# A change to a kernel

A Trainium2 kernel in Tile for eight cores. Each change is traced through the code before it is run; then its result is given, and at the end why.

## The inputs

From the reference program:

~~~python
kernel_name = 'mk_xattn_ffn_d2_seqx_r4_a006cb'
~~~

The reference program's inputs, by name, type and shape, before any split over the cores:

~~~text
x: bfloat16 [4, 512, 512]
ctx_1024: bfloat16 [4, 512, 256]
fside_BxSx2_0: bfloat16 [4, 512, 2]
L0_xattn_Wq: bfloat16 [128, 256]
L0_xattn_bq: bfloat16 [128]
L0_xattn_Wk: bfloat16 [128, 256]
L0_xattn_bk: bfloat16 [128]
L0_ffn_gate_w: bfloat16 [8, 512]
L0_ffn_gate_proj: bfloat16 [8, 352, 512]
L0_ffn_up_proj: bfloat16 [8, 352, 512]
L0_ffn_down_proj: bfloat16 [8, 512, 352]
L1_xattn_Wq: bfloat16 [512, 512]
L1_xattn_Wkv: bfloat16 [256, 1024]
L1_xattn_Wout: bfloat16 [512, 512]
L1_xattn_bout: bfloat16 [512]
L1_ffn_Wg: bfloat16 [1408, 512]
L1_ffn_Wu: bfloat16 [1408, 512]
L1_ffn_Wd: bfloat16 [512, 1408]
L1_ffn_Wr: bfloat16 [8, 512]
L1_ffn_Ag: bfloat16 [8, 16, 512]
L1_ffn_Bg: bfloat16 [8, 1408, 16]
L1_ffn_Au: bfloat16 [8, 16, 512]
L1_ffn_Bu: bfloat16 [8, 1408, 16]
L1_ffn_Ad: bfloat16 [8, 16, 1408]
L1_ffn_Bd: bfloat16 [8, 512, 16]
~~~

## The kernel

This version passes the check below. Parts that the changes do not touch are left out, as marked.

~~~python
import numpy as np
import concourse.bass as bass
from concourse import mybir
BF = mybir.dt.bfloat16
FH = mybir.dt.float16
F32 = mybir.dt.float32
U32 = mybir.dt.uint32
A = mybir.AluOpType
AF = mybir.ActivationFunctionType
X = mybir.AxisListType.X
EPS = 1e-5
CORES = [list(range(8))]
FO = (0, 128, 224)
def input_shard_spec():
    return {
        "x": (("core_a", "core_b"), "hbm", None),
        "ctx_1024": (("core_a", "core_b"), None, None),
        "fside_BxSx2_0": (("core_a", "core_b"), None, None),
    }
def _const_table():
    f = 10000.0 ** (-np.arange(4, dtype=np.float64) / 4)
    fk = np.tile(np.concatenate([f, f]), (128, 1))
    iota8 = np.tile(np.arange(8), (128, 1))
    rows = (np.arange(128) >= 32).astype(np.float32)[:, None]
    return np.concatenate([fk, iota8, rows, np.eye(128)], axis=1).astype(np.float32)
def _slot_table():
    slots = np.tile(np.arange(128) - 1000.0, (128, 1))
    before = np.triu(np.ones((128, 128)), 1)
    return np.concatenate([slots, before], axis=1).astype(np.float16)
def kernel(tc, ins, outs):
    nc = tc.nc
    V, S, G, T, D = nc.vector, nc.scalar, nc.gpsimd, nc.tensor, nc.sync
    from contextlib import ExitStack
    es = ExitStack()
    with es:
        cst = es.enter_context(tc.sbuf_pool(name="cst", bufs=1))
        wrk = es.enter_context(tc.sbuf_pool(name="wrk", bufs=2))
# ... lines 38 to 40 left out
        def ct(shape, dt, name):
            return cst.tile(shape, dt, name=name)
        PB = {"s": 3, "gu": 2, "acc": 1, "aacc": 1, "av": 1}
        def bank(tag, name, shape=None, dt=F32):
            return ps.tile(shape or [128, 512], dt, name=name, tag=tag, bufs=PB[tag])
        RB = {"pe": 6, "rp": 2, "l12": 2, "l3": 2, "l4": 2}
        def r1k(name, tag, dt=FH, shape=None):
            return wrk.tile(shape or [128, 512], dt, name=name, tag=tag, bufs=RB[tag])
        TB = {"lT12": 4, "lT3": 2, "lT4": 4}
        ET = mybir.EngineType
# ... lines 51 to 60 left out
        slots, before = tab2[:, 0:128], tab2[:, 128:256]
# ... lines 62 to 69 left out
        S.dma_start(out=bqk[:, 0:1], in_=ins["L0_xattn_bq"].rearrange("(p o) -> p o", o=1))
        S.dma_start(out=bqk[:, 1:2], in_=ins["L0_xattn_bk"].rearrange("(p o) -> p o", o=1))
        S.dma_start(out=xt[0][:], in_=ins["x"][0, 0:128, :])
        S.dma_start(out=xt[1][:], in_=ins["x"][0, 128:256, :])
        S.dma_start(out=tab[:], in_=tab_d[:, :])
        S.dma_start(out=tab2[:], in_=tab2_d[:, :])
        S.dma_start(out=pos[:, 0:4, :], in_=ins["fside_BxSx2_0"][0].rearrange("(j p) c -> p j c", p=128))
        S.activation(out=warm[:], in_=mhalf[:], func=AF.Exp)
# ... lines 78 to 82 left out
        with nc.allow_non_contiguous_dma(reason="four-byte rows"):
# ... lines 84 to 88 left out
        rowm = tab[:, 16:17]
        identF = tab[:, 17:145]
        rw = ct([16, 512], BF, "rw")
        wkv = wrk.tile([128, 2, 1024], BF, name="wkv", tag="wkvo", bufs=1)
# ... lines 93 to 98 left out
        gT, uT, d01, d2 = [], [], [], []
        wqn = ct([128, 4, 512], BF, "wqn")
        boutb = ct([128, 512], BF, "boutb")
        bnat = [
            cst.tile([128, 8, 176], BF, name="bgn"),
            cst.tile([128, 8, 176], BF, name="bun"),
            cst.tile([128, 8, 64], BF, name="bdn"),
        ]
        for c in range(4):
            r = slice(c * 704, (c + 1) * 704)
            q = slice(c * 1024, (c + 1) * 1024)
            gT.append(w0w.tile([128, 4, 704], BF, name=f"gT{c}"))
            uT.append(w0w.tile([128, 4, 704], BF, name=f"uT{c}"))
            d01.append(w0w.tile([128, 2, 1024], BF, name=f"d01_{c}"))
            d2.append(w0w.tile([128, 1, 1024], BF, name=f"d2_{c}"))
# ... lines 114 to 124 left out
        identH = ct([128, 128], FH, "identH")
        identB = ct([128, 128], BF, "identB")
# ... lines 127 to 132 left out
        def rope_angles():
# ... lines 134 to 140 left out
            MAGIC = 12582912.0
# ... lines 142 to 148 left out
        def rope_tables():
            S.activation(out=sc[:], in_=kk1[:], func=AF.Sin)
            G.tensor_copy(C16[:], sc[:, 0].unsqueeze(3).to_broadcast([128, 6, 8, 2]))
            G.tensor_scalar(out=nS8[:], in0=sc[:, 1], scalar1=-1.0, scalar2=None, op0=A.mult)
        def ln_sums(src, nm):
            st = wrk.tile([128, 6], F32, name="st_" + nm, tag="st_" + nm, bufs=1)
            V.bn_stats(out=st[:], in_=src)
            return st
        def ln_stats(src, nm, st=None):
            st = st or ln_sums(src, nm)
            mv = wrk.tile([128, 2], F32, name="mv_" + nm, tag="mv_" + nm, bufs=1)
            ve = wrk.tile([128, 1], F32, name="ve_" + nm, tag="ve_" + nm, bufs=1)
            rs = wrk.tile([128, 1], F32, name="rs_" + nm, tag="rs_" + nm, bufs=1)
            V.bn_aggr(out=mv[:], in_=st[:])
            V.tensor_scalar_add(ve[:], mv[:, 1:2], EPS)
            G.tensor_tensor(out=rs[:], in0=ve[:], in1=mhalf[:], op=A.pow)
            return mv, rs
        def ln_apply(src, dst, stats):
            mv, rs = stats
            V.tensor_scalar(out=dst, in0=src, scalar1=mv[:, 0:1], scalar2=rs[:], op0=A.subtract, op1=A.mult)
        def layernorm(src, dst, nm):
            ln_apply(src, dst, ln_stats(src, nm))
        def top2(lg, nm):
            t8 = wrk.tile([128, 8], F32, name="t8" + nm, tag="t8" + nm[0])
            ix = wrk.tile([128, 8], U32, name="ix" + nm, tag="ix" + nm[0])
            ixf = wrk.tile([128, 2], F32, name="ixf" + nm, tag="ixf" + nm[0])
            oh = wrk.tile([128, 2, 8], F32, name="oh" + nm, tag="oh" + nm[0])
            V.max(out=t8[:], in_=lg)
            V.max_index(out=ix[:], in_max=t8[:], in_values=lg)
            V.tensor_copy(ixf[:], ix[:, 0:2])
            for s in range(2):
                V.tensor_scalar(out=oh[:, s, :], in0=iota8, scalar1=ixf[:, s : s + 1], scalar2=None, op0=A.is_equal)
            return t8, oh
        def transposed(src, nm, tag, eng, ltag):
            p = bank(tag, "tp" + nm, [128, 4, 128], FH)
            for k in range(4):
                T.transpose(p[:, k, :], src[:, k * 128 : (k + 1) * 128], identH[:])
            dst = wrk.tile([128, 4, 128], FH, name="lT" + nm, tag=ltag, bufs=TB[ltag])
            if eng is S:
                S.copy(dst[:], p[:])
            else:
                V.tensor_copy(dst[:], p[:])
            return dst
        gates = {}
        def gate_act(pg, F, tanh, key):
            g = gates[key] = wrk.tile([128, 2, 128], FH, name="ga", tag="ga", bufs=6)
            S.activation(
                out=g[:, 0:F], in_=pg[:, 0, 0:F], func=AF.Tanh if tanh else AF.Silu, scale=0.5 if tanh else 1.0
            )
        def gate_mul(pg, F, tanh, key):
            g = gates.pop(key)
            if tanh:
                V.scalar_tensor_tensor(
                    out=g[:, 0:F], in0=g[:, 0:F], scalar=1.0, in1=pg[:, 0, 0:F], op0=A.add, op1=A.mult
                )
            return g
        xr = [ct([128, 512], F32, f"xr{t}") for t in range(2)]
        l2T = []
        TANH = {(1, 0): False, (1, 1): False}
        CAP = 128
        marks, keys, picks = [], [], []
        selT = ct([128, 2, 8, 128], FH, "selT")
        flag0 = ct([1, 1], U32, "flag0")
        def select(kh, t, e4):
            es_ = slice(4 * e4, 4 * e4 + 4)
            V.tensor_tensor(
                out=selb[:, 0, t, es_],
                in0=slots.unsqueeze(1).to_broadcast([128, 4, 128]),
                in1=kh[:, es_].unsqueeze(2).to_broadcast([128, 4, 128]),
                op=A.is_equal,
            )
        def route0(t):
            p = bank("gu", "rt", [128, 8])
            for k in range(4):
                T.matmul(p[:], lhsT=l2T[t][:, k, :], rhs=rwT[:, k, 0:8], start=k == 0, stop=k == 3)
            yield
            lg = wrk.tile([128, 8], F32, name="lg", tag="lg")
            V.tensor_copy(lg[:], p[:])
            t8, oh = top2(lg[:], f"r{t}")
            picks.append((t8, oh))
            m = wrk.tile([128, 8], FH, name="m", tag="m")
            marks.append(m)
            V.tensor_tensor(out=m[:], in0=oh[:, 0, :], in1=oh[:, 1, :], op=A.add)
            yield
            p = bank("gu", "sl", [128, 8])
            T.matmul(p[:], lhsT=before, rhs=m[:], start=True, stop=t == 0)
            if t:
                T.matmul(p[:], lhsT=one[:].to_broadcast([128, 128]), rhs=marks[0][:], start=False, stop=True)
                pc = bank("gu", "cn", [1, 8])
                for i in range(2):
                    T.matmul(pc[:], lhsT=one[:], rhs=marks[i][:], start=i == 0, stop=i == 1)
            yield
            kh = wrk.tile([128, 8], FH, name="kh", tag="kh")
            keys.append(kh)
            V.scalar_tensor_tensor(out=kh[:], in0=m[:], scalar=-1000.0, in1=p[:], op0=A.mult, op1=A.add)
            select(kh, t, 0)
            yield
            select(kh, t, 1)
            if t:
                cmax = wrk.tile([1, 1], F32, name="cmax", tag="cmax")
                V.tensor_reduce(out=cmax[:], in_=pc[:], axis=X, op=A.max)
                V.tensor_scalar(out=flag0[:], in0=cmax[:], scalar1=float(CAP), scalar2=None, op0=A.is_gt)
            yield
            tw = weights(t)
            yield
            twh = wrk.tile([128, 8], FH, name="twh", tag="twh")
# ... lines 255 to 262 left out
        def weights(t):
            t8, oh = picks[t]
            w2 = wrk.tile([128, 2], F32, name="w2", tag="w2")
            ee = wrk.tile([128, 1], F32, name="ee", tag="ee")
            V.tensor_tensor(out=ee[:], in0=t8[:, 0:1], in1=t8[:, 1:2], op=A.subtract)
            S.activation(out=ee[:], in_=ee[:], func=AF.Tanh, scale=0.5)
            for k, sg in ((0, 0.5), (1, -0.5)):
                V.tensor_scalar(out=w2[:, k : k + 1], in0=ee[:], scalar1=sg, scalar2=0.5, op0=A.mult, op1=A.add)
            tw = wrk.tile([128, 8], F32, name="tw", tag="tw")
            V.tensor_scalar(out=tw[:], in0=oh[:, 0, :], scalar1=w2[:, 0:1], scalar2=None, op0=A.mult)
            V.scalar_tensor_tensor(out=tw[:], in0=oh[:, 1, :], scalar=w2[:, 1:2], in1=tw[:], op0=A.mult, op1=A.add)
            return tw
        def slots_T(t):
            p = bank("acc", "selp", [128, 8, 128], FH)
            for e in range(8):
                T.transpose(p[:, e, :], selb[:, 1, t, e, :], identH[:])
            (S.copy if t else V.tensor_copy)(selT[:, t], p[:])
        def dispatch(e4):
            for d in range(4):
                p = bank("gu" if e4 or d == 3 else "s", "xg")
                for t in range(2):
                    T.matmul(
                        p[:],
                        lhsT=l2[t][:, d * 128 : (d + 1) * 128],
                        rhs=selb[:, 0, t, 4 * e4 : 4 * e4 + 4, :].rearrange("p e s -> p (e s)"),
                        start=t == 0,
                        stop=t == 1,
                    )
                (S.copy if d % 2 else V.tensor_copy)(
                    xg[:, 4 * e4 : 4 * e4 + 4, d, :], p[:].rearrange("p (e s) -> p e s", e=4)
                )
                yield
        def overflow():
            f = nc.values_load(flag0[0:1, 0:1], engines=(ET.PE, ET.DVE, ET.Activation))
            with tc.If(f > 0):
                tws = [weights(t) for t in range(2)]
                for e in range(8):
                    sl = r1k("osl", "pe", FH, [128, 2, 2, 128])
                    for t in range(2):
                        k2 = wrk.tile([128, 1], F32, name="k2", tag="k2")
                        V.tensor_scalar_add(k2[:], keys[t][:, e : e + 1], -float(CAP))
                        V.tensor_scalar(out=sl[:, 0, t], in0=slots, scalar1=k2[:], scalar2=None, op0=A.is_equal)
                        V.tensor_scalar(
                            out=sl[:, 1, t], in0=sl[:, 0, t], scalar1=tws[t][:, e : e + 1], scalar2=None, op0=A.mult
                        )
                    p = bank("av", "ox", [128, 4, 128])
                    for d in range(4):
                        for t in range(2):
                            T.matmul(
                                p[:, d, :],
                                lhsT=l2[t][:, d * 128 : (d + 1) * 128],
                                rhs=sl[:, 0, t],
                                start=t == 0,
                                stop=t == 1,
                            )
                    xe = r1k("oxe", "pe", FH, [128, 4, 128])
                    V.tensor_copy(xe[:], p[:])
                    p = bank("av", "oT", [128, 2, 128], FH)
                    for t in range(2):
                        T.transpose(p[:, t, :], sl[:, 1, t], identH[:])
                    slT = r1k("oslT", "pe", FH, [128, 2, 128])
                    V.tensor_copy(slT[:], p[:])
                    hs = []
                    for c in range(3):
                        f0 = (e % 2) * 352 + FO[c]
                        pg = bank("av", "ogu", [128, 2, 128])
                        for gi, w in ((0, gT), (1, uT)):
                            for d in range(4):
                                T.matmul(
                                    pg[:, gi, :],
                                    lhsT=w[e // 2][:, d, f0 : f0 + 128],
                                    rhs=xe[:, d, :],
                                    start=d == 0,
                                    stop=d == 3,
                                )
                        g = r1k("og", "pe", BF, [128, 2, 128])
                        hs.append(g)
                        S.activation(out=g[:, 0], in_=pg[:, 0], func=AF.Silu)
                        V.scalar_tensor_tensor(
                            out=g[:, 1], in0=pg[:, 1], scalar=rowm if c == 2 else 1.0, in1=g[:, 0], op0=A.mult, op1=A.mult
                        )
                    y = bank("av", "oy")
                    for c in range(3):
                        T.matmul(y[:], lhsT=hs[c][:, 1], rhs=down_w(e, c), start=c == 0, stop=c == 2)
                    ye = r1k("oye", "pe", BF)
                    V.tensor_copy(ye[:], y[:])
                    for t in range(2):
                        y = bank("av", "oo")
                        T.matmul(y[:], lhsT=slT[:, t], rhs=ye[:], start=True, stop=True)
                        V.tensor_tensor(out=xr[t][:], in0=y[:], in1=xr[t][:], op=A.add)
        Kx = ct([128, 8, 512], FH, "Kx")
        Vx = ct([128, 4, 32, 17], BF, "Vx")
        Qz = []
        krx = [ct([128, 32, 32], FH, f"krx{j}") for j in range(2)]
        qrx = [ct([128, 32, 32], FH, f"qrx{t}") for t in range(2)]
        def rope_steps(p, j, dst):
            ra = r1k("ra", "rp")
            rb = r1k("rb", "rp")
            V.tensor_tensor(
                out=ra[:].rearrange("p (h d) -> p h d", h=32),
                in0=p[:].rearrange("p (h d) -> p h d", h=32),
                in1=C16[:, j].rearrange("p a b -> p (a b)").unsqueeze(1).to_broadcast([128, 32, 16]),
                op=A.mult,
            )
            yield
            pv = p[:].rearrange("p (h d two) -> p h d two", h=32, two=2)
            rv = rb[:].rearrange("p (h d two) -> p h d two", h=32, two=2)
            for o, s in ((0, nS8[:, j]), (1, S8[:, j])):
                V.tensor_tensor(
                    out=rv[:, :, :, o], in0=pv[:, :, :, 1 - o], in1=s.unsqueeze(1).to_broadcast([128, 32, 8]), op=A.mult
                )
            yield
            V.tensor_tensor(
                out=dst[:, :, 0:16],
                in0=ra[:].rearrange("p (h d) -> p h d", h=32),
                in1=rb[:].rearrange("p (h d) -> p h d", h=32),
                op=A.add,
            )
            yield
        LIMIT = 200.0
        kn = ct([128, 4, 32], BF, "kn")
        knm = ct([128, 1], BF, "knm")
        kmax = ct([1, 1], F32, "kmax")
        def norms(src, dst, square=True):
            if square:
                sq = r1k("sq", "rp", BF, [128, 32, 16])
                G.tensor_tensor(out=sq[:], in0=src[:, :, 0:16], in1=src[:, :, 0:16], op=A.mult)
            else:
                sq = src
            for w in (8, 4, 2):
                G.tensor_tensor(out=sq[:, :, 0:w], in0=sq[:, :, 0:w], in1=sq[:, :, w : 2 * w], op=A.add)
            G.tensor_tensor(out=dst, in0=sq[:, :, 0], in1=sq[:, :, 1], op=A.add)
        def top_norm(col, out, tag):
            p = bank(tag, "tn", [1, 128])
            T.matmul(p[:], lhsT=col, rhs=identB[:], start=True, stop=True)
            V.tensor_reduce(out=out, in_=p[:], axis=X, op=A.max)
        unsafe = {}
        def check(t, qs, tag):
            qn = wrk.tile([128, 1], BF, name="qn", tag="qn")
            qmax = wrk.tile([1, 1], F32, name="qmax", tag="qmax")
            V.tensor_reduce(out=qn[:], in_=qs[:], axis=X, op=A.max)
            yield
            top_norm(qn[:], qmax[:], tag)
            flag = unsafe[t] = wrk.tile([1, 1], U32, name="flag", tag="flag")
            V.tensor_scalar(
                out=flag[:], in0=qmax[:], scalar1=kmax[:], scalar2=LIMIT * LIMIT, op0=A.mult, op1=A.is_ge
            )
        def place_queries(t, tag, split=False):
            ps_ = [bank(tag, "qxp", [128, 4, 128], FH) for _ in range(2)]
            for g in range(8):
                T.transpose(
                    ps_[g // 4][:, g % 4, :], qrx[t][:, 4 * g : 4 * g + 4, :].rearrange("p h u -> p (h u)"), identH[:]
                )
            yield
            for gh in range(2):
                for i in range(4):
                    r = slice(32 * i, 32 * i + 32)
                    gs = slice(gh * 4, gh * 4 + 4)
                    if split and gh:
                        S.copy(Qz[t][r, gs, i, :], ps_[gh][r])
                    else:
                        V.tensor_copy(Qz[t][r, gs, i, :], ps_[gh][r])
                    if not split and i % 2:
                        yield
        def shift_queries(t, tag):
            f = nc.values_load(unsafe[t][0:1, 0:1], engines=(ET.PE, ET.DVE))
            with tc.If(f > 0):
                for g in range(8):
                    for i in range(4):
                        r = slice(32 * i, 32 * i + 32)
                        p = bank("s", "S")
                        T.matmul(p[:], lhsT=Qz[t][r, g, i, :], rhs=Kx[r, g, :], start=True, stop=True)
                        mx = wrk.tile([128, 1], F32, name="mx", tag="mx", bufs=4)
                        V.tensor_reduce(out=mx[:], in_=p[:], axis=X, op=A.max)
                        V.tensor_scalar(
                            out=qrx[t][:, 4 * g + i, 16:17], in0=mx[:], scalar1=-1.0 / 256, scalar2=None, op0=A.mult
                        )
                for _ in place_queries(t, tag):
                    pass
        def clear_keys():
            G.memset(Vx[:, :, :, 16:17], 1.0)
            for j in range(2):
                G.memset(krx[j][:, :, 17:32], 0.0)
                G.memset(krx[j][:, :, 16:17], 256.0)
        def clear_queries(t):
            Qz.append(wrk.tile([128, 8, 4, 128], FH, name=f"Qz{t}", tag=f"qz{t}", bufs=1))
            for g in range(8):
                tc.keep_in_program_order(G.memset(Qz[t][:, g], 0.0))
        def vals(j, tag="av"):
            p = bank(tag, "vv")
            for c in range(2):
                T.matmul(
                    p[:],
                    lhsT=ctxT[:, c, j * 128 : (j + 1) * 128],
                    rhs=wkv[:, c, 512:1024],
                    start=c == 0,
                    stop=c == 1,
                )
            S.copy(Vx[:, j, :, 0:16], p[:].rearrange("p (h d) -> p h d", h=32))
        kps = {}
        def keys_mm(j):
            p = kps[j] = bank("av" if j else "aacc", "kk")
            for c in range(2):
                T.matmul(
                    p[:],
                    lhsT=ctxT[:, c, j * 128 : (j + 1) * 128],
                    rhs=wkv[:, c, 0:512],
                    start=c == 0,
                    stop=c == 1,
                )
        def keys_t(j):
            p = bank("av" if j else "aacc", "kxp", [128, 8, 128], FH)
            for g in range(8):
                T.transpose(
                    p[:, g, :], krx[j % 2][:, 4 * g : 4 * g + 4, :].rearrange("p h u -> p (h u)"), identH[:]
                )
            S.copy(Kx[:, :, j * 128 : (j + 1) * 128], p[:])
        bgT = ct([128, 1408], BF, "bgT")
        buT = ct([128, 1408], BF, "buT")
        bdT = ct([128, 512], BF, "bdT")
        srts = {}
        NA = (11, 11, 4)
        def sort(n_):
            if True:
                src, na = bnat[n_], NA[n_]
                srts[n_] = wrk.tile([128, 11, 128], BF, name="srt", tag="srt", bufs=2)
                tc.keep_in_program_order(
                    G.tensor_copy(
                        srts[n_][:, 0:na, :].rearrange("p a (e r) -> p a e r", e=8),
                        src[:].rearrange("p e (a r) -> p a e r", a=na),
                    )
                )
        def lora_b():
            for n_, dst in enumerate((bgT, buT, bdT)):
                na = NA[n_]
                dv = dst[:].rearrange("p (q a) -> p a q", a=na)
                for a0 in range(0, na, 4):
                    an = min(4, na - a0)
                    p = bank("aacc", "bt", [128, 4, 128], BF)
                    for a in range(an):
                        T.transpose(p[:, a, :], srts[n_][:, a0 + a, :], identB[:])
                    yield
                    S.copy(dv[:, a0 : a0 + an, :], p[:, 0:an, :])
                    yield
                    yield
                if n_ == 0:
                    sort(2)
        GROUPS0, last_mm = [], [None]
        for e in range(0, 8, 2):
            GROUPS0 += [[(e, 0), (e, 1)], [(e + 1, 0), (e + 1, 1)], [(e, 2), (e + 1, 2)]]
        def down_w(e, c):
            q, o = e // 2, (e % 2) * 512
            return d01[q][:, c, o : o + 512] if c < 2 else d2[q][:, 0, o : o + 512]
        ct0, at0 = [], [0]
        def ffn0():
            N = len(GROUPS0)
            pgs, hws, ys, yes, outb = {}, {}, {}, {}, []
            for k in range(N + 4):
                at0[0] = k
                if k < N:
                    pg = pgs[k] = bank("s", "gu0", [128, 2, 2, 128])
                    for gi, w in ((0, gT), (1, uT)):
                        for fi, (e, c) in enumerate(GROUPS0[k]):
                            f0 = (e % 2) * 352 + FO[c]
                            for d in range(4):
                                T.matmul(
                                    pg[:, gi, fi, :],
                                    lhsT=w[e // 2][:, d, f0 : f0 + 128],
                                    rhs=xg[:, e, d, :],
                                    start=d == 0,
                                    stop=d == 3,
                                )
                        if gi == 1:
                            gate_act(pg, 2, False, ("f0", k))
                        yield
                if 1 <= k <= N:
                    i = k - 1
                    sg = gate_mul(pgs[i], 2, False, ("f0", i))
                    hws[i] = wrk.tile([128, 2, 128], BF, name="hw", tag="hw", bufs=4)
                    V.scalar_tensor_tensor(
                        out=hws[i][:],
                        in0=pgs[i][:, 1],
                        scalar=rowm if GROUPS0[i][0][1] == 2 else 1.0,
                        in1=sg[:],
                        op0=A.mult,
                        op1=A.mult,
                    )
                if 3 <= k < N + 3:
                    i = k - 3
                    for fi, (e, c) in enumerate(GROUPS0[i]):
                        if c == 0:
                            ys[e] = bank("gu", "yo")
                        T.matmul(ys[e][:], lhsT=hws[i][:, fi, :], rhs=down_w(e, c), start=c == 0, stop=c == 2)
                        if c == 2:
                            yes[e] = wrk.tile([128, 512], BF, name="ye", tag="ye", bufs=3)
                            (S.copy if e % 2 else V.tensor_copy)(yes[e][:], ys[e][:])
                if k >= 4 and GROUPS0[k - 4][0][1] == 2:
                    if not outb:
                        outb += [bank("acc", "out0"), bank("aacc", "out1")]
                    for t in range(2):
                        for e, _ in GROUPS0[k - 4]:
# ... lines 564 to 566 left out
                yield
            V.tensor_tensor(out=xr[0][:], in0=outb[0][:], in1=xr[0][:], op=A.add)
            ct0.append(ln_stats(xr[0][:], "c0"))
            V.tensor_tensor(out=xr[1][:], in0=outb[1][:], in1=xr[1][:], op=A.add)
        ans = {}
        def att_prep(t, prep):
            l3 = r1k(f"l3_{t}", "l3")
            if t:
                st = ln_stats(xr[t][:], f"c{t}")
                for _ in range(6):
                    yield
            else:
                st = ct0[0]
                keep_warm(4, "acc")
                yield
                yield
            ln_apply(xr[t][:], l3[:], st)
            if t == 0:
                V.tensor_reduce(out=knm[:], in_=kn[:].rearrange("p j h -> p (j h)"), axis=X, op=A.max)
            yield
            yield
            G.tensor_tensor(out=xr[t][:], in0=xr[t][:], in1=boutb[:], op=A.add)
            p = bank(prep, f"tpc{t}", [128, 4, 128], FH)
            for k in range(4):
                T.transpose(p[:, k, :], l3[:, k * 128 : (k + 1) * 128], identH[:])
            if t == 0:
                top_norm(knm[:], kmax[:], "av")
                keep_warm(2, "acc")
            l3T = wrk.tile([128, 4, 128], FH, name=f"lTc{t}", tag="lT3", bufs=2)
            V.tensor_copy(l3T[:], p[:])
            yield
            yield
            yield
            p = bank(prep, "qq")
            for d in range(4):
                T.matmul(p[:], lhsT=l3T[:, d, :], rhs=wqn[:, d, :], start=d == 0, stop=d == 3)
            if t == 0:
                keep_warm(6, "acc")
            yield
            yield
            rope = rope_steps(p, 4 + t, qrx[t])
            next(rope)
            yield
            next(rope)
            qs = wrk.tile([128, 32], BF, name="qs", tag="qs")
            if t == 0:
                sq = r1k("sq", "pe", BF, [128, 32, 16])
                S.activation(out=sq[:], in_=p[:].rearrange("p (h d) -> p h d", h=32), func=AF.Square)
                norms(sq, qs[:], square=False)
            yield
            for _ in rope:
                yield
            if t == 1:
                norms(qrx[t], qs[:])
            yield
            yield from place_queries(t, prep, split=t == 0)
            if t:
                yield
                yield
            yield from check(t, qs, prep)
            yield
        done = [0]
        def att_units():
            pes, avs = {}, {}
            def values(n):
                t, u = n // 32, n % 32
                g, j = u // 4, u % 4
                if u == 0:
                    ans[t] = r1k(f"an{t}", "l3")
                anv = ans[t][:].rearrange("p (h d) -> p h d", h=32)
                if u % 16 == 0:
                    avs[g // 4] = bank("av", f"av{t}", [128, 16, 17])
                av, pe = avs[g // 4], pes.pop(n)
                for i in range(4):
                    h = 4 * g + i
                    T.matmul(
                        av[:, h % 16, :],
                        lhsT=pe[:, i * 128 : (i + 1) * 128],
                        rhs=Vx[:, j, h, :],
                        start=(h % 16 == 0 and j == 0),
                        stop=j == 3,
                        skip_group_check=True,
                    )
                if u % 16 == 15:
                    gh = u // 16
                    rd = wrk.tile([128, 16], F32, name="rd", tag="rd")
                    V.reciprocal(out=rd[:], in_=av[:, :, 16])
                    V.tensor_tensor(
                        out=anv[:, gh * 16 : gh * 16 + 16, :],
                        in0=av[:, :, 0:16],
                        in1=rd[:].unsqueeze(2).to_broadcast([128, 16, 16]),
                        op=A.mult,
                    )
            for n in range(64):
                t, u = n // 32, n % 32
                g, j = u // 4, u % 4
                p = bank("s", "S")
                T.matmul(
                    p[:],
                    lhsT=Kx[:, g, j * 128 : (j + 1) * 128],
                    rhs=Qz[t][:, g].rearrange("p i q -> p (i q)"),
                    start=True,
                    stop=True,
                )
                pes[n] = r1k("pe", "pe", BF)
                S.activation(out=pes[n][:], in_=p[:], func=AF.Exp, scale=0.25)
                if n >= 2:
                    values(n - 2)
                done[0] = n + 1
                yield
            values(62)
            values(63)
        def att_end(t, tag):
            an = ans[t]
            yield
            p = bank(tag, f"tpn{t}", [128, 4, 128], FH)
            for k in range(4):
                T.transpose(p[:, k, :], an[:, k * 128 : (k + 1) * 128], identH[:])
            yield
            anT = wrk.tile([128, 4, 128], FH, name=f"lTn{t}", tag="lT3", bufs=2)
            (S.copy if t else V.tensor_copy)(anT[:], p[:])
            yield
            p = bank(tag, "po")
            for d in range(4):
                T.matmul(p[:], lhsT=anT[:, d, :], rhs=wout[:, d, :], start=d == 0, stop=d == 3)
            yield
            yield
            V.tensor_tensor(out=xr[t][:], in0=p[:], in1=xr[t][:], op=A.add)
            yield
        GROUPS1 = [(0, 1), (2, 3), (4, 5), (6, 7), (8, 9), (10,)]
        l4Ts, mTs, xas = {}, {}, {}
        def ffn1_prep(t, prep):
            l4 = r1k(f"l4_{t}", "l4")
            st = ln_stats(xr[t][:], f"d{t}")
            for _ in range(5):
                yield
            ln_apply(xr[t][:], l4[:], st)
            yield
            p = bank(prep, f"tpd{t}", [128, 4, 128], FH)
            for k in range(4):
                T.transpose(p[:, k, :], l4[:, k * 128 : (k + 1) * 128], identH[:])
            yield
            l4T = l4Ts[t] = wrk.tile([128, 4, 128], FH, name=f"lTd{t}", tag="lT4", bufs=4)
            (S.copy if t else V.tensor_copy)(l4T[:], p[:])
            yield
        def ffn1_route(t, prep):
# ... lines 713 to 717 left out
            lg = wrk.tile([128, 8], F32, name="lg1", tag="lg1")
            V.tensor_copy(lg[:], p[:])
            nm = wrk.tile([128, 1], F32, name="nm", tag="nm")
            ex = wrk.tile([128, 8], F32, name="ex", tag="ex")
            sx = wrk.tile([128, 1], F32, name="sx", tag="sx")
            pr = wrk.tile([128, 2], F32, name="pr", tag="pr")
            mk = wrk.tile([128, 4, 8], FH, name="mk", tag="mk")
# ... lines 725 to 739 left out
            mT = mTs[t] = wrk.tile([128, 4, 128], FH, name="mT", tag="lT4", bufs=4)
            V.tensor_copy(mT[:, 0:2], p[:, 0:2])
            xa = xas[t] = wrk.tile([128, 2, 2, 128], FH, name="xa", tag="xa")
# ... lines 743 to 761 left out
            else:
# ... lines 763 to 765 left out
                e2 = wrk.tile([128, 8], F32, name="e2", tag="e2")
# ... lines 767 to 787 left out
        def ffn1(t, tags, ob, acct, aacct, lag, ntanh):
            l4T = l4Ts[t]
            N = len(GROUPS1)
            gus, hbs, hss = {}, {}, {}
            accs = []
            def open_acc():
                accs.append(bank(acct, f"acc1_{t}"))
                accs.append(bank(aacct, f"aacc{t}", [128, 2, 128]))
            def base(g):
# ... lines 797 to 811 left out
                hbs[g] = wrk.tile([128, 2, 128], BF, name="hb", tag="hb", bufs=6)
                hss[g] = wrk.tile([128, 2, 2, 128], BF, name="hs", tag="hs", bufs=6)
# ... lines 814 to 827 left out
            def mul(g, k):
                F = len(GROUPS1[g])
# ... lines 830 to 900 left out
            dm = wrk.tile([128, 2, 128], BF, name="dm", tag="dm")
# ... lines 902 to 912 left out
        wz = ct([128, 128], BF, "wz")
        def keep_warm(n, tag):
            p = bank(tag, "wz")
            for _ in range(n):
                T.matmul(
                    p[:].rearrange("p (a b) -> p a b", a=4),
                    lhsT=wz[:],
                    rhs=wz[:].unsqueeze(1).to_broadcast([128, 4, 128]),
                    start=True,
                    stop=True,
                )
        def warmer(ns, tag):
            for n in ns:
                if n:
                    keep_warm(n, tag)
                yield
        def run(*gens, until=None, steps=10**6, unit=10**6):
            live = [[g, n, 0] for g, n in gens]
            for _ in range(steps):
                if not live or done[0] >= unit:
                    return
                k = min(live, key=lambda v: (v[2] + 1) / v[1])
                try:
                    next(k[0])
                    k[2] += 1
                except StopIteration:
                    live.remove(k)
                    if k[0] is until:
                        return
        def chain(*gs):
            for g in gs:
                yield from g
        WgT = WuT = agT = auT = WdT = adT = every = wout = None
        def late_out():
            nonlocal wout
            wout = wrk.tile([128, 4, 512], BF, name="wout", tag="wkvo", bufs=1)
            D.dma_start(out=wout[:], in_=ins["L1_xattn_Wout"].rearrange("(k p) n -> p k n", p=128))
        def late_weights():
            nonlocal WgT, WuT, agT, auT, WdT, adT, every
            es0.close()
            late = es.enter_context(tc.sbuf_pool(name="late", bufs=1, reuse_waits="tile"))
            WgT = late.tile([128, 4, 1408], BF, name="WgT")
            WuT = late.tile([128, 4, 1408], BF, name="WuT")
            agT = late.tile([128, 4, 128], BF, name="agT")
            auT = late.tile([128, 4, 128], BF, name="auT")
            WdT = late.tile([128, 11, 512], BF, name="WdT")
            adT = late.tile([128, 11, 128], BF, name="adT")
            every = [
                [late.tile([128, 8, 512 // n], BF, name=f"every{t}{i}") for i in range(n)] for t, n in enumerate((1, 2))
            ]
            D.dma_start(out=agT[:], in_=ins["L1_ffn_Ag"].rearrange("e r d -> (e r) d"), transpose=True)
            D.dma_start(out=auT[:], in_=ins["L1_ffn_Au"].rearrange("e r d -> (e r) d"), transpose=True)
            D.dma_start(out=WgT[:], in_=ins["L1_ffn_Wg"][:, :], transpose=True)
            D.dma_start(out=WuT[:], in_=ins["L1_ffn_Wu"][:, :], transpose=True)
            D.dma_start(out=WdT[:], in_=ins["L1_ffn_Wd"][:, :], transpose=True)
            D.dma_start(out=adT[:], in_=ins["L1_ffn_Ad"].rearrange("e r d -> (e r) d"), transpose=True)
        def gather(t):
            n = len(ob[t])
            with tc.collective(replica_groups=CORES, shared_outs=[e[:] for e in every[t]], sems=n) as cc:
                for e, o, sem in zip(every[t], ob[t], cc.sems):
                    cc.remote_dma_broadcast_einops(e[:], o[:], remote_sem=sem, repeat="R p f -> S p R f")
                for e, sem in zip(every[t], cc.sems):
                    cc.wait_inc(sem, 16, acquire=[e[:]])
            with tc.If(nc.sync.partition_id() == 0):
                rows = outs[0].rearrange("b (h t p) (n d) -> t n p (b h) d", h=2, t=2, n=n)
                for i, e in enumerate(every[t]):
                    D.dma_start(out=rows[t, i], in_=e[:])
# ... lines 980 to 986 left out
        with tc.manual_schedule(engines={ET.PE, ET.Activation, ET.DVE}):
# ... lines 988 to 1006 left out
            def energy(i, tag="s"):
                p = bank(tag, "en")
                T.matmul(p[:], lhsT=qT[:, i * 128 : (i + 1) * 128], rhs=kT[:], start=True, stop=True)
                mx = wrk.tile([128, 1], F32, name="mx", tag="mx", bufs=4)
                V.tensor_reduce(out=mx[:], in_=p[:], axis=X, op=A.max, negate=True)
                P0.append(r1k(f"P0_{i}", "pe"))
                sums.append(wrk.tile([128, 1], F32, name="ss", tag="ss", bufs=4))
                S.activation(out=P0[i][:], in_=p[:], func=AF.Exp, bias=mx[:], scale=1.0, accum_out=sums[i][:])
            def diag(i):
                V.reciprocal(out=sums[i][:], in_=sums[i][:])
                dg.append(ct([128, 128], FH, f"dg{i}"))
                V.tensor_scalar(out=dg[i][:], in0=identH[:], scalar1=sums[i][:], scalar2=None, op0=A.mult)
# ... lines 1019 to 1030 left out
            for k in range(4):
                T.transpose(pr_[:, k, :], rw[:, k * 128 : (k + 1) * 128], identB[0:16, 0:16])
            diag(2)
            diag(3)
            sa.append(ln_stats(xt[1][:], "a1", st1))
            V.tensor_copy(rwT[:], pr_[:])
            for j in range(4):
# ... lines 1038 to 1048 left out
                if j == 0:
                    S.copy(attT[:, j, :], p[:])
                elif j == 2:
                    S.copy(attT[:, j, :], p[:])
                else:
                    V.tensor_copy(attT[:, j, :], p[:])
            rope_angles()
            l1T.append(transposed(l1[1], "a1", "gu", S, "lT12"))
            xm = []
            for t in range(2):
                xm.append(bank("acc" if t == 0 else "gu", "xm"))
                for j in range(4):
                    T.matmul(xm[t][:], lhsT=l1T[t][:, j, :], rhs=attT[:, j, :], start=j == 0, stop=j == 3)
            S.activation(out=warm[:], in_=mhalf[:], func=AF.Silu)
            rope_tables()
            vals(1, "s")
            vals(2, "s")
            l2 = [r1k(f"l2_{t}", "l12") for t in range(2)]
            V.tensor_tensor(out=xr[0][:], in0=xm[0][:], in1=xt[0][:], op=A.add)
            sb0 = ln_stats(xr[0][:], "b0")
            V.tensor_tensor(out=xr[1][:], in0=xm[1][:], in1=xt[1][:], op=A.add)
            ln_apply(xr[0][:], l2[0][:], sb0)
            l2T.append(transposed(l2[0], "b0", "gu", S, "lT12"))
            selb = wrk.tile([128, 2, 2, 8, 128], FH, name="selb", tag="qz0", bufs=1)
            xg = wrk.tile([128, 8, 4, 128], FH, name="xg", tag="qz1", bufs=1)
            r0, r1 = route0(0), route0(1)
            next(r0)
            sb1 = ln_stats(xr[1][:], "b1")
            vals(3, "s")
            keys_mm(1)
            keep_warm(2, "s")
            next(r0)
            ln_apply(xr[1][:], l2[1][:], sb1)
            next(r0)
            l2T.append(transposed(l2[1], "b1", "gu", S, "lT12"))
            next(r1)
            keep_warm(5, "s")
            next(r0)
            next(r1)
            next(r1)
            next(r1)
            g0 = dispatch(0)
            next(g0)
            next(g0)
            next(r0)
            next(g0)
            next(r1)
            for _ in g0:
                pass
            f0, g1 = ffn0(), dispatch(1)
            next(f0)
            next(f0)
            for i in range(4):
                next(g1)
                next(f0)
            for r in (r0, r1, r0, r1):
                next(r, None)
                next(f0)
            for t in range(2):
                G.memset(qrx[t][:, :, 16:32], 0.0)
            def rest():
                for j in range(4):
                    yield from rope_steps(kps[j], j, krx[j % 2])
                    norms(krx[j % 2], kn[:, j])
                    if j < 2:
                        yield
                        yield
                        keys_t(j)
                        yield
                        yield
                    if 1 <= j < 3:
                        keys_mm(j + 1)
                        yield
                        yield
            rk = rest()
            run((f0, 3), (rk, 3), steps=6)
            slots_T(0)
            run((f0, 2), (rk, 2), steps=4)
            slots_T(1)
            clear_queries(0)
            run((f0, 18), (rk, 23), until=rk)
            late_out()
            sort(0)
            sort(1)
            while at0[0] < 12:
                next(f0)
            overflow()
            for _ in f0:
                pass
            clear_queries(1)
            late_weights()
            S.activation(out=warm[:], in_=mhalf[:], func=AF.Exp)
            def keys_lora():
                for j in (2, 3):
                    keys_t(j)
                    yield
                    yield
                yield from lora_b()
            p0, lb = att_prep(0, "s"), keys_lora()
            run((p0, 25), (lb, 20), until=p0)
            shift_queries(0, "s")
            ua = att_units()
            p1 = att_prep(1, "gu")
            run((ua, 20), (p1, 26), (lb, 20), until=p1)
            run((ua, 2), (lb, 2), unit=22)
            shift_queries(1, "gu")
            run((ua, 2), (lb, 2), unit=34)
            for _ in lb:
                pass
            e0 = chain(att_end(0, "gu"), ffn1_prep(0, "aacc"))
            run((ua, 14), (e0, 15), until=e0)
            r0 = ffn1_route(0, "aacc")
            f10 = ffn1(0, ["gu", "gu", "s", "s", "s"], ob[0], "acc", "aacc", 2, 2)
            run((ua, 16), (r0, 16), (f10, 6), until=ua)
            for _ in r0:
                pass
            e1 = chain(att_end(1, "av"), ffn1_prep(1, "av"))
            run((e1, 17), (f10, 12), (warmer((0, 1, 1), "acc"), 17), until=e1)
            f11 = ffn1(1, ["gu", "s", "s", "s", "gu", "gu"], ob[1], "acc", "aacc", 2, 0)
            r1 = ffn1_route(1, "av")
            run((r1, 20), (f10, 14), steps=12)
            run((r1, 12), (f10, 9), (f11, 7), until=f10)
            gather(0)
            run((r1, 10), (f11, 9), until=r1)
            for _ in f11:
                pass
        gather(1)
~~~

## The check

Each version is built for the chip and then run in the instruction-level simulator with its race detector on. The run must end, and the outputs must be finite and agree with the reference within bounds. A version can fail by a data race, a semaphore race, a deadlock, NaN or inf, wrong values, a read of memory that it has not written, or a refusal by the build. The simulator fills memory that was never written with NaN and refuses most reads of bytes that still belong to an earlier tile. Tile gives a tile its slot at its first write; tiles of one tag take their slots in the order in which the code first writes them, while other ready work may be reordered; a deadlock over slots is found when the kernel is built.

## Change 1, to the kernel above

~~~diff
--- before.py
+++ after.py
@@ -292,11 +292,10 @@
                     xg[:, 4 * e4 : 4 * e4 + 4, d, :], p[:].rearrange("p (e s) -> p e s", e=4)
                 )
                 yield
-        def overflow():
-            f = nc.values_load(flag0[0:1, 0:1], engines=(ET.PE, ET.DVE, ET.Activation))
-            with tc.If(f > 0):
+        def overflow(full, experts):
+            with tc.If(full > 0):
                 tws = [weights(t) for t in range(2)]
-                for e in range(8):
+                for e in experts:
                     sl = r1k("osl", "pe", FH, [128, 2, 2, 128])
                     for t in range(2):
                         k2 = wrk.tile([128, 1], F32, name="k2", tag="k2")
@@ -305,16 +304,14 @@
                         V.tensor_scalar(
                             out=sl[:, 1, t], in0=sl[:, 0, t], scalar1=tws[t][:, e : e + 1], scalar2=None, op0=A.mult
                         )
-                    p = bank("av", "ox", [128, 4, 128])
+                    p = bank("av", "ox")
+                    for t in range(2):
+                        T.matmul(p[:], lhsT=sl[:, 0, t], rhs=l2[t][:], start=t == 0, stop=t == 1)
+                    xs = r1k("oxs", "pe")
+                    V.tensor_copy(xs[:], p[:])
+                    p = bank("av", "oxT", [128, 4, 128], FH)
                     for d in range(4):
-                        for t in range(2):
-                            T.matmul(
-                                p[:, d, :],
-                                lhsT=l2[t][:, d * 128 : (d + 1) * 128],
-                                rhs=sl[:, 0, t],
-                                start=t == 0,
-                                stop=t == 1,
-                            )
+                        T.transpose(p[:, d, :], xs[:, d * 128 : (d + 1) * 128], identH[:])
                     xe = r1k("oxe", "pe", FH, [128, 4, 128])
                     V.tensor_copy(xe[:], p[:])
                     p = bank("av", "oT", [128, 2, 128], FH)
@@ -323,27 +320,30 @@
                     slT = r1k("oslT", "pe", FH, [128, 2, 128])
                     V.tensor_copy(slT[:], p[:])
                     hs = []
+                    for gi, w in ((0, gT), (1, uT)):
+                        pg = bank("av", "ogu", [128, 352])
+                        for d in range(4):
+                            T.matmul(
+                                pg[:],
+                                lhsT=xe[:, d, :],
+                                rhs=w[e // 2][:, d, (e % 2) * 352 : (e % 2) * 352 + 352],
+                                start=d == 0,
+                                stop=d == 3,
+                            )
+                        hs.append(r1k("oh", "pe", BF, [128, 352]))
+                        if gi == 0:
+                            S.activation(out=hs[0][:], in_=pg[:], func=AF.Silu)
+                        else:
+                            V.tensor_tensor(out=hs[1][:], in0=pg[:], in1=hs[0][:], op=A.mult)
+                    p = bank("av", "ohT", [128, 3, 128], BF)
                     for c in range(3):
-                        f0 = (e % 2) * 352 + FO[c]
-                        pg = bank("av", "ogu", [128, 2, 128])
-                        for gi, w in ((0, gT), (1, uT)):
-                            for d in range(4):
-                                T.matmul(
-                                    pg[:, gi, :],
-                                    lhsT=w[e // 2][:, d, f0 : f0 + 128],
-                                    rhs=xe[:, d, :],
-                                    start=d == 0,
-                                    stop=d == 3,
-                                )
-                        g = r1k("og", "pe", BF, [128, 2, 128])
-                        hs.append(g)
-                        S.activation(out=g[:, 0], in_=pg[:, 0], func=AF.Silu)
-                        V.scalar_tensor_tensor(
-                            out=g[:, 1], in0=pg[:, 1], scalar=rowm if c == 2 else 1.0, in1=g[:, 0], op0=A.mult, op1=A.mult
-                        )
+                        T.transpose(p[:, c, :], hs[1][:, FO[c] : FO[c] + 128], identB[:])
+                    hT = r1k("ohT", "pe", BF, [128, 3, 128])
+                    V.tensor_copy(hT[:, 0:2], p[:, 0:2])
+                    V.tensor_scalar(out=hT[:, 2], in0=p[:, 2], scalar1=rowm, scalar2=None, op0=A.mult)
                     y = bank("av", "oy")
                     for c in range(3):
-                        T.matmul(y[:], lhsT=hs[c][:, 1], rhs=down_w(e, c), start=c == 0, stop=c == 2)
+                        T.matmul(y[:], lhsT=hT[:, c], rhs=down_w(e, c), start=c == 0, stop=c == 2)
                     ye = r1k("oye", "pe", BF)
                     V.tensor_copy(ye[:], y[:])
                     for t in range(2):
@@ -502,7 +502,7 @@
                     for a in range(an):
                         T.transpose(p[:, a, :], srts[n_][:, a0 + a, :], identB[:])
                     yield
-                    S.copy(dv[:, a0 : a0 + an, :], p[:, 0:an, :])
+                    (V.tensor_copy if n_ else S.copy)(dv[:, a0 : a0 + an, :], p[:, 0:an, :])
                     yield
                     yield
                 if n_ == 0:
@@ -601,29 +601,35 @@
             for d in range(4):
                 T.matmul(p[:], lhsT=l3T[:, d, :], rhs=wqn[:, d, :], start=d == 0, stop=d == 3)
             if t == 0:
-                keep_warm(6, "acc")
+                keep_warm(5, "acc")
             yield
             yield
             rope = rope_steps(p, 4 + t, qrx[t])
             next(rope)
             yield
             next(rope)
-            qs = wrk.tile([128, 32], BF, name="qs", tag="qs")
+            qs = wrk.tile([128, 32], F32 if t == 0 else BF, name="qs", tag=f"qs{t}", bufs=1)
             if t == 0:
                 sq = r1k("sq", "pe", BF, [128, 32, 16])
                 S.activation(out=sq[:], in_=p[:].rearrange("p (h d) -> p h d", h=32), func=AF.Square)
-                norms(sq, qs[:], square=False)
+                V.tensor_reduce(out=qs[:], in_=sq[:], axis=X, op=A.add)
             yield
             for _ in rope:
                 yield
             if t == 1:
                 norms(qrx[t], qs[:])
             yield
-            yield from place_queries(t, prep, split=t == 0)
             if t:
-                yield
-                yield
-            yield from check(t, qs, prep)
+                yield from place_queries(t, prep)
+                yield
+                yield
+                yield from check(t, qs, prep)
+            else:
+                place = place_queries(t, prep, split=True)
+                next(place)
+                yield from check(t, qs, "av")
+                for _ in place:
+                    pass
             yield
         done = [0]
         def att_units():
@@ -1106,46 +1112,53 @@
                 next(f0)
             for t in range(2):
                 G.memset(qrx[t][:, :, 16:32], 0.0)
+            full = nc.values_load(flag0[0:1, 0:1], engines=(ET.PE, ET.DVE, ET.Activation))
             def rest():
-                for j in range(4):
+                for j in range(2):
+                    yield from rope_steps(kps[j], j, krx[j])
+                    norms(krx[j], kn[:, j])
+                    yield
+                yield
+                for j in range(2):
+                    keys_t(j)
+                    yield
+                    yield
+                overflow(full, range(4))
+                for j in (2, 3):
+                    keys_mm(j)
+                    yield
+                    yield
                     yield from rope_steps(kps[j], j, krx[j % 2])
                     norms(krx[j % 2], kn[:, j])
-                    if j < 2:
-                        yield
-                        yield
-                        keys_t(j)
-                        yield
-                        yield
-                    if 1 <= j < 3:
-                        keys_mm(j + 1)
-                        yield
-                        yield
+                    yield
+                    yield
             rk = rest()
-            run((f0, 3), (rk, 3), steps=6)
+            run((f0, 6), (rk, 6), steps=12)
             slots_T(0)
             run((f0, 2), (rk, 2), steps=4)
             slots_T(1)
             clear_queries(0)
-            run((f0, 18), (rk, 23), until=rk)
+            run((f0, 18), (rk, 18), until=rk)
             late_out()
             sort(0)
             sort(1)
             while at0[0] < 12:
                 next(f0)
-            overflow()
+            overflow(full, range(4, 8))
+            for j in (2, 3):
+                keys_t(j)
+                next(f0)
             for _ in f0:
                 pass
             clear_queries(1)
             late_weights()
             S.activation(out=warm[:], in_=mhalf[:], func=AF.Exp)
-            def keys_lora():
-                for j in (2, 3):
-                    keys_t(j)
-                    yield
-                    yield
-                yield from lora_b()
-            p0, lb = att_prep(0, "s"), keys_lora()
-            run((p0, 25), (lb, 20), until=p0)
+            p0, lb = att_prep(0, "s"), lora_b()
+            run((p0, 25), (lb, 9), steps=3)
+            for _ in range(6):
+                next(lb)
+            for _ in p0:
+                pass
             shift_queries(0, "s")
             ua = att_units()
             p1 = att_prep(1, "gu")
@@ -1153,10 +1166,10 @@
             run((ua, 2), (lb, 2), unit=22)
             shift_queries(1, "gu")
             run((ua, 2), (lb, 2), unit=34)
+            e0 = chain(att_end(0, "gu"), ffn1_prep(0, "aacc"))
+            run((ua, 14), (e0, 15), (lb, 12), until=e0)
             for _ in lb:
                 pass
-            e0 = chain(att_end(0, "gu"), ffn1_prep(0, "aacc"))
-            run((ua, 14), (e0, 15), until=e0)
             r0 = ffn1_route(0, "aacc")
             f10 = ffn1(0, ["gu", "gu", "s", "s", "s"], ob[0], "acc", "aacc", 2, 2)
             run((ua, 16), (r0, 16), (f10, 6), until=ua)
~~~

### Trace

1. Hunks in order.
 - `overflow(full, experts)`: takes the flag value and an expert range. The body is regrouped with tags "pe" (6 slots) and "av" (1 bank). Gathering is now slots×512 followed by transposes, and gate/up is now slots×352 followed by transposes.
 - `lora_b`: the copy out of "aacc" moves to DVE for n_ = 1, 2.
 - `att_prep`: one warm matmul fewer. `qs` is F32 for t = 0 under tag `qs0`, reduced on DVE. `check` for t = 0 uses "av" and sits between the transposes and copies of `place_queries`.
 - Main: `full` is loaded early. `rest` is reordered with `overflow(full, range(4))` inside it. The step counts change, `keys_t(2)` and `keys_t(3)` move before `late_weights`, and `lb` is run differently.

2. Is flag0 written before `full = nc.values_load(...)`? Route0(1) writes it in its fifth stretch. The printed nexts of r1 before ffn0 starts are 1, then 3, then 1, so five. The write precedes the load in trace order, on the same tile.

3. New overflow body, shapes.
 - `lhsT=sl[:, 0, t], rhs=l2[t][:]` gives slots×512 in F32, exactly 2 KiB, one bank.
 - `xs` is FH, the transposes go to an FH tile with identH, and `xe[:, d, :]` is d×slot.
 - `lhsT=xe[:, d, :]` with rhs of 352 columns gives slot×352, 1408 bytes.
 - `hs[1]` is BF and is transposed into a BF tile with identB. The last slice is 224:352, inside 352. Rows 0-31 of it repeat columns 224-255 of slice 1, and `scalar1=rowm` zeroes them as before.
 - The DVE product has one PSUM and one SBUF input, which is legal. PSUM is written only by PE here, with the transposes keeping the input dtype.

4. Can "pe" run out inside the body? Tiles per expert are osl, oxs, oxe, oslT, oh, oh, ohT and oye, eight on six slots. The seventh (ohT) needs one free: osl's last reader is the oT transpose, traced earlier. The eighth (oye) can take oxs, read by the oxT transposes. The next osl finds oxe free after the gate/up matmuls. oslT lives to "oo" and holds one slot only. Every "av" tile there is evacuated before the next one is written. `tws` holds two tiles of tag tw with two slots. No wait points forward.

5. Does "acc" still work with ffn0? While k < 12, ffn0 has three yields per k, so next number 3k+1 enters k. `out0` and `out1` open at k = 6 (GROUPS0[2] is the c = 2 pair), in f0's next 21. Nexts before the first run are 2 + 4 + 4 = 10. `steps=12` alternates, giving f0 16 and rk 6, then slots_T(0). Four more steps give f0 18 and rk 8, then slots_T(1). Both selp tiles come before next 21.

6. Does `keys_t(0)`, which takes "aacc", come before `out1` holds that bank to the end of ffn0? The nexts of rest are 1-3 rope 0, 4 norms, 5-7 rope 1, 8 norms, 9 the bare yield, and 10 keys_t(0). In the 18:18 run f0 goes first on ties: f0 19, rk 9, f0 20, rk 10, f0 21. So kxp0 is written and its S.copy issued one step before out1. The margin is a single step, but the order holds: kk0, kxp0, out1.

7. Order on "av": kk1 is read by rope 1 (rk 5-7), and kxp1 comes at rk 12. At rk 14 come overflow and then kk2. Rope 2 reads kk2 before keys_mm(3), and kk3 is read by rope 3. Then come overflow(4..7), kxp2 and kxp3. Each first write is traced after the last access of its predecessor.

8. Are krx and kn overwritten early? `krx[j % 2]` for j = 2 is written after keys_t(0) and norms 0, and j = 3 after keys_t(1). keys_t(2) and keys_t(3) follow both ropes and read krx[0] and krx[1], which nothing rewrites. Columns 16:32 keep clear_keys' data, as rope writes only 0:16. On tag "rp" the trace order is ra, rb, sq, ra, rb, sq, where rb waits on the Pool norms traced earlier, so no cycle.

9. Does f0 run out under the bare `next(f0)`? Rest has 13 yields before overflow and 7 for each of two j, 27 in all, with Stop on next 28. From rk 9 to 28 f0 goes 19 to 38. Next 37 is k = 12 and 38 is k = 13, so the `while at0[0] < 12` loop does nothing. The two added nexts are k = 14 and k = 15 (39, 40). Next 41 would end it, and the for loop takes that. No StopIteration escapes.

10. Overflow inside ffn0: xr[t] is added to in the If and again at the end of ffn0. Both are DVE read-modify-writes in program order. l2, keys, picks and gT/uT/d01 are alive until `late_weights`, which comes after the second call. The open sums in ys, out0 and out1 sit in banks "gu", "acc" and "aacc", while the body writes only "av", so no clear of has_written bits reaches them (the Trainium skill's PSUM page limits a clear to the bank written). Experts 0-3 and 4-7 cover all eight once.

11. wkv and wout share tag wkvo. The last reader of wkv is keys_mm(3), inside rest, and `late_out()` follows rest's end. clear_queries(0) takes selb's slot after slots_T(1). clear_queries(1) takes xg's slot after ffn0 ends.

12. att_prep(0): `qs` F32 [128,32] receives an add reduction of [128,32,16], so accumulation goes to F32. The following max into BF selects one value. sq in "pe" is no longer changed in place. `next(place)` takes two "s" banks of three, with qq already read by rope and Square. `check` on "av" uses the bank after the tn tile for kmax, before values() opens it. kmax is written before `scalar1=kmax[:]`. The copies into Qz[0] finish before shift_queries(0).

13. Does lb collide with ffn1_prep(0,"aacc")? lora_b has 9 + 9 + 3 = 21 yields. `steps=3` gives p0, p0, lb; six more make 7, so a bt tile is pending in "aacc". p0 uses only "s", "acc" and "av". att_prep(1) has 26 yields; its 27th key is 27/26, so lb may take 20 steps and needs only 15. lb ends there, before e0 starts, and the later `(lb, 12)` entry is just removed. sort(2) takes a "srt" slot after srts[0] was read.

14. lora_b's copies on DVE read BF PSUM and write SBUF, which is legal. qs space grows by tens of bytes. The left-out parts of ffn0 and route0 are not guessed at.

15. Forecast: no fault follows from the printed lines. The riskiest new access is keys_t(0)'s use of "aacc" one step before `out1`; the tie rule in `run` with `(f0, 18), (rk, 18)` closes it. The remaining doubt is the conditional block placed in the middle of ffn0, with a register value held over a long stretch. The version is expected to pass.

Verdict before the run: it passes the check (chance of passing: 80 in 100).

### Result

The version passed the check.

## Why change 1 passed

A near version was refused by the build:

~~~text
ValueError: Not accumulating in float32! This might be a precision bug. Fix or silence `with nc.allow_low_precision(reason=...):`
~~~

From that version to this one:

~~~diff
--- before.py
+++ after.py
@@ -503,5 +503,5 @@
                         T.transpose(p[:, a, :], srts[n_][:, a0 + a, :], identB[:])
                     yield
-                    (S.copy if n_ == 0 and a0 < 8 else V.tensor_copy)(dv[:, a0 : a0 + an, :], p[:, 0:an, :])
+                    (V.tensor_copy if n_ else S.copy)(dv[:, a0 : a0 + an, :], p[:, 0:an, :])
                     yield
                     yield
@@ -609,5 +609,5 @@
             yield
             next(rope)
-            qs = wrk.tile([128, 32], BF, name="qs", tag="qs")
+            qs = wrk.tile([128, 32], F32 if t == 0 else BF, name="qs", tag=f"qs{t}", bufs=1)
             if t == 0:
                 sq = r1k("sq", "pe", BF, [128, 32, 16])
~~~

The refusal lies in `att_prep` for `t == 0`. The change replaces the Pool `norms` call with `V.tensor_reduce(out=qs[:], in_=sq[:], axis=X, op=A.add)`. The near version kept `qs` as `BF`, so an add reduction over 16 squares wrote bf16, and the build stopped with "Not accumulating in float32!". The message names no line, but of the two places that differ only this one feeds an accumulation; the other only picks the engine of a plain copy. `F32 if t == 0 else BF` keeps this version legal. For `t == 1`, `norms` uses elementwise `tensor_tensor` adds. The `A.max` reductions into BF `qn` and `knm` were accepted and sum nothing. The rule comes from the message.

The tightest ordering is on the single "aacc" bank. After `slots_T(1)`, f0 has had 18 nexts and rk 8. In `run((f0, 18), (rk, 18), until=rk)` ties go to f0: f0 19, rk 9, f0 20, rk 10 with `keys_t(0)`, then f0 21, which opens `out1`. So `kxp` and its copy precede the tile that holds the bank until ffn0 ends. `keys_t(1)` to `keys_t(3)` use "av", where each first write is traced after the last access of its predecessor. An order in which `out1` comes first is not run. The simulator pass settles nothing about the chip.

The trace in hindsight. The forecast was right. Step 12 decided the legality: "accumulation goes to F32", with the later max into BF only selecting a value. Step 6 decided the tightest order, with `keys_t(0)` at rk 10 and `out1` at f0 21. Recounted and correct: eight "pe" tiles on six slots, 27 yields in rest, f0 at 38 when rk stops, 21 yields in `lora_b`, 26 in `att_prep(1)`, and 15 remaining lb steps out of 20 allowed. The result settles, for this check, the doubt in step 15 about the conditional block inside ffn0 and the long-held register value. Step 6 rests in part on left-out lines: the call of `keys_mm(0)` and the matmuls that first write `out0` and `out1` are not printed, so its order is counted from the printed `bank` calls.

To carry over. When a sum moves from elementwise adds to a `tensor_reduce` with `op=A.add`, check that its output tile is float32, even if the old tile was bf16. When generators are reinterleaved over a one-slot PSUM tag, count the nexts up to the tile that holds the bank longest.
